# A change to a kernel

A Trainium2 kernel in raw Bass. Each change is traced through the code before it is run; then its result is given, and at the end why.

## The inputs

From the reference program:

~~~python
kernel_name = 'mk_conv_attn_hybrid_d4_conv_nchw128_r4_6cc230'
~~~

The reference program's inputs, by name, type and shape:

~~~text
x: float32 [32, 32, 16, 16]
L0_conv_g: float32 [32]
L0_conv_w_qkv: float32 [384, 32]
L0_conv_mem_kv: float32 [2, 4, 32, 4]
L0_conv_w_out: float32 [32, 128]
L0_conv_b_out: float32 [32]
L1_conv_weight_comp: float32 [32, 169]
L1_conv_kpe: float32 [1, 1, 51, 51]
L2_attn_v_matrix: float32 [4, 8, 1, 32, 32]
L2_attn_q_matrix: float32 [4, 8, 1, 32, 32]
L2_ffn_router_w: float32 [32, 8]
L2_ffn_router_b: float32 [8]
L2_ffn_expert_w: float32 [8, 32, 32]
L2_ffn_expert_b: float32 [8, 32]
L3_attn_Wq: float32 [32, 32]
L3_attn_bq: float32 [32]
L3_attn_Wk: float32 [32, 32]
L3_attn_bk: float32 [32]
L3_attn_Wv: float32 [32, 32]
L3_attn_bv: float32 [32]
L3_attn_Wu: float32 [32, 64]
L3_attn_bu: float32 [64]
L3_attn_pos_w: float32 [1023]
L3_attn_ln_gamma: float32 [64]
L3_attn_ln_beta: float32 [64]
L3_attn_Wf: float32 [64, 32]
L3_attn_bf: float32 [32]
L3_ffn_ffn_w1: float32 [33, 19, 32, 128]
L3_ffn_ffn_b1: float32 [33, 19, 128]
L3_ffn_ffn_w2: float32 [33, 19, 128, 32]
L3_ffn_ffn_b2: float32 [33, 19, 32]
L3_ffn_wq: float32 [33, 19, 32, 32]
L3_ffn_wk: float32 [33, 19, 32, 32]
L3_ffn_wv: float32 [33, 19, 32, 32]
L3_ffn_wo: float32 [33, 19, 32, 32]
L3_ffn_attn_mask: bool [33, 19]
L3_ffn_ffn_mask: bool [33, 19]
~~~

## The kernel

This version passes the check below. Parts that the changes do not touch are left out, as marked.

~~~python
import concourse.bass as bass
import numpy as np
from concourse import mybir
from contextlib import ExitStack
F32 = mybir.dt.float32
BF16 = mybir.dt.bfloat16
I32 = mybir.dt.int32
ALU = mybir.AluOpType
ACT = mybir.ActivationFunctionType
AXX = mybir.AxisListType.X
B, C, H, W = 32, 32, 16, 16
N = H * W
J, G = 4, 8
S = N // 128
COLS = G * N
CH = 512
NCH = COLS // CH
# ... lines 18 to 27 left out
E = 8
# ... lines 29 to 38 left out
        mm = pe.matmul(m.ps[32 * q:32 * q + 32, bank, 0:NQ], m.gather[:, g, :],
                       sq[:, g * N + q * NQ:g * N + (q + 1) * NQ], start=first, stop=final)
# ... lines 41 to 57 left out
def keep_busy(pe, m, bank, n, what=None):
    t = m.lasting if what is None else what
    for _ in range(n):
        pe.matmul(m.ps[:, bank, :], t[:, 0:128], t[:, 0:CH], start=True, stop=True)
def token_norm(m, sem, name, parts, outs, eps, mean_w, gamma=None, ready=None):
# ... lines 63 to 72 left out
    ps = m.ps
    sq = [m.tmpA, m.tmpB]
# ... lines 75 to 126 left out
def linear_attention(nc, m, sem, d):
    ps = m.ps
# ... lines 129 to 131 left out
    xn, ek, qt, qf = m.tmpA, m.ek, m.qtok, m.r0
# ... lines 133 to 178 left out
    added = sem("la_added")
# ... lines 180 to 193 left out
    with nc.Block() as block:
        @block.tensor
        def _(pe):
            pe.wait_ge(m.tables_loaded, 16 * 2)
            for g in range(G):
# ... lines 199 to 202 left out
                mm = gather_squares(pe, m, 4, m.tmpB, g, g == 0, g == G - 1)
# ... lines 204 to 243 left out
            def query_transposes(u):
# ... lines 245 to 249 left out
                for j in range(J):
                    mm = pe.transpose(ps[:, 7 - u % 2, j * 128:(j + 1) * 128], qt[:, u, j, :], m.ident[:, :])
# ... lines 252 to 287 left out
            pe.transpose(ps[0:MEM, 5, 0:128], m.kem[:, :], m.ident[:, :]).then_inc(mem_ready, 1)
# ... lines 289 to 325 left out
        def _(dve):
# ... lines 327 to 332 left out
            for g in range(BY_ACT, G):
                c = slice(g * N, (g + 1) * N)
                dve.tensor_tensor(m.tmpB[:, c], m.z[:, c], m.z[:, c], ALU.mult).then_inc(squared_v, 1)
# ... lines 336 to 375 left out
            def invert_sums(u):
                dve.wait_ge(qexp_done, u + 1)
                dve.tensor_reduce(by_head(q_stat(m.qsum, u)), q_unit(u), AXX, ALU.add).then_inc(qsum_ready, 1)
                dve.wait_ge(qsum_ready, u + 1)
                dve.reciprocal(q_stat(m.qinv, u), q_stat(m.qsum, u)).then_inc(qinv_ready, 1)
            def sum_context(n):
                bank, b0, b1 = W2_BANKS[n]
                dve.wait_ge(w2_ready, n + 1)
                dve.tensor_tensor(m.w2sum[:, b0:b1, :], ps[:, bank, 0:(b1 - b0) * 33].rearrange("p (b c) -> p b c", c=33),
                                  m.kmem[:, b0:b1, :], ALU.add).then_inc(w2_summed, 1)
# ... lines 386 to 411 left out
            dve.tensor_tensor(m.w2[:, :, :], m.w2sum[:, :, 0:C],
                              m.ksum[:, :, None].broadcast_to([128, B, C]), ALU.mult).then_inc(w2_scaled, 1)
            for k in range(NCH):
                c = slice(k * CH, (k + 1) * CH)
                dve.wait_ge(out_ready, k + 1)
                dve.scalar_tensor_tensor(m.x[:, c], ps[:, k, :], m.bout[:, 0:1], m.x[:, c],
                                         ALU.add, ALU.add).then_inc(added, 1)
        @block.scalar
        def _(act):
            for g in range(BY_ACT):
                c = slice(g * N, (g + 1) * N)
                act.activation(m.tmpB[:, c], m.x[:, c], ACT.Square, bias=m.shift8[:, g:g + 1],
# ... lines 424 to 428 left out
            def copy_values(u):
                i = u % RND
                act.activation(m.vtok1[u][:, :, :, 0:C],
                               ps[:, 4:8, i * 128:(i + 1) * 128].rearrange("p j (h c) -> p j h c", h=HEADS),
                               ACT.Copy).then_inc(v_copied, 1)
# ... lines 434 to 440 left out
            def copy_queries(u):
                g, s = divmod(u, S)
                act.wait_ge(qt_ready, u + 1)
                act.activation(qf[:, :, :].rearrange("p (j g) n -> p j g n", j=J)[:, :, g, s * 128:(s + 1) * 128],
                               ps[:, 7 - u % 2, :].rearrange("p (j n) -> p j n", j=J), ACT.Copy).then_inc(qt_copied, 1)
# ... lines 446 to 477 left out
        def _(sp):
# ... lines 479 to 485 left out
            sp.wait_ge(classes, CLASSES)
            sp.dma_start(m.scratch_w, m.wclass[:, :, :]).then_inc(m.classes_stored, 16)
            sp.wait_ge(m.classes_stored, 16)
            for half, dst in enumerate((m.bl, m.br)):
                for q in range(8):
                    src = bass.AP(tensor=m.scratch_w.tensor, offset=m.scratch_w.offset + (q + half) * (2 * R + 1),
                                  ap=[[1, W], [CLASSES * (2 * R + 1), C], [1, W]])
                    sp.dma_start(dst[16 * q:16 * q + 16, :, :], src).then_inc(m.loaded_classes, 16)
        @block.gpsimd
        def _(pool):
            built = sem("la_pool")
            pool.wait_ge(m.lasting_loaded, 16 * 2)
            pool.tensor_copy(m.identb[:, :], m.ident[:, :]).then_inc(built, 1)
            pool.memset(m.memvo[:, :, C:C + 1], 1.0).then_inc(built, 1)
            pool.memset(m.kparts[:, :, :], 0.0).then_inc(built, 1)
            for u in range(UN):
                last = pool.memset(m.vtok1[u][:, :, :, C:C + 1], 1.0)
            last.then_inc(ones_set, 1)
            pool.wait_ge(m.early_loaded, 16)
            wc = m.wcomp[:, :].rearrange("c (a b) -> c a b", a=CONV_P)
            for q, (lo, hi) in enumerate(CLASS_SPANS):
                n = hi - lo + 1
                pool.tensor_copy(m.wclass[:, :, R - hi:R - lo + 1],
                                 wc[:, CLASS0:CLASS0 + CLASSES, CLASS0 + q:CLASS0 + q + 1]
                                 .broadcast_to([C, CLASSES, n])).then_inc(classes, 1)
            km = m.kmax[:, :].rearrange("p (j g) -> p j g", j=J)
            left = m.kleft[:, :].rearrange("p (j g) -> p j g", j=J)
            part = [m.kparts[:, :, i:3 * G:3] for i in range(3)]
            pool.wait_ge(built, 3)
            pool.wait_ge(km_ready, 1)
            pool.tensor_copy(part[0], km).then_inc(parts, 1)
            pool.wait_ge(parts, 1)
            pool.tensor_tensor(left, km, part[0], ALU.subtract).then_inc(parts, 1)
            pool.wait_ge(parts, 2)
            pool.tensor_copy(part[1], left).then_inc(parts, 1)
            pool.wait_ge(parts, 3)
            pool.tensor_tensor(part[2], left, part[1], ALU.subtract).then_inc(parts, 1)
            pool.wait_ge(f_done, 1)
            pool.wait_ge(w2mem_copied, 1)
            for half in range(2):
                g = slice(half * G // 2, (half + 1) * G // 2)
                pool.tensor_tensor(m.kmem[:, half * B // 2:(half + 1) * B // 2, :].rearrange("p (g j) c -> p g j c", j=J),
                                   m.kfac[:, :].rearrange("p (j g) -> p g j", j=J)[:, g, :].unsqueeze(3)
                                   .broadcast_to([128, G // 2, J, 33]),
                                   m.w2mem[:, None, None, :].broadcast_to([128, G // 2, J, 33]),
                                   ALU.mult).then_inc(memterm, 1)
            for u in range(UN):
                pool.wait_ge(qinv_ready, u + 1)
                pool.tensor_tensor(q_unit(u), q_unit(u), by_head(q_stat(m.qinv, u)).unsqueeze(3)
                                   .broadcast_to([128, J, HEADS, DH]), ALU.mult).then_inc(qnorm_done, 1)
def peripheral_convolution(nc, m, sem, d):
    ps = m.ps
    zt = m.tmpA
    T = m.big
    yt_ready = sem("cv_zt_ready")
    yt_copied = sem("cv_zt_copied")
    t_ready = sem("cv_t_ready")
    t_copied_a = sem("cv_t_copied_a")
    t_copied_v = sem("cv_t_copied_v")
    turned = sem("cv_turned")
    turned_copied = sem("cv_turned_copied")
    made = sem("cv_made")
# ... lines 548 to 555 stand in the diff
    norm = second_norm(m, sem, d)
    order = [(t, by_act) for i in range(HR) for t, by_act in ((i, False), (HR + i, True), (H + i, False))]
    made_by = [[n for n, (_, by_act) in enumerate(order) if by_act == who] for who in (True, False)]
    def source(t):
        return (1, t) if t < HR else (0, t - HR)
# ... lines 561 to 574 stand in the diff
            norm.sp(sp)
            sp.wait_ge(turned_copied, 1)
            last = d.pos_w.shape[0] - 1
# ... lines 578 to 595 stand in the diff
            pe.matmul(ps[:, 4, :], m.exchange[:, :], m.kmat_rev[:, :, :].rearrange("p s n -> p (s n)"),
                      start=True, stop=True).then_inc(turned, 1)
            keep_busy(pe, m, 7, 5)
            for q in range(NCH):
                pe.wait_ge(norm.done, 2 * (q + 1))
                for i in range(4):
                    t = 4 * q + i
                    mm = pe.transpose(ps[:, q, i * 128:(i + 1) * 128], m.z[:, t * 128:(t + 1) * 128], m.ident[:, :])
                mm.then_inc(yt_ready, 1)
            pe.wait_ge(norm.cast, 6)
            pe.wait_ge(norm.left, 4)
            for w, (t, _) in enumerate(order):
                half, y = source(t)
                if w < 4:
                    pe.wait_ge(yt_copied, w + 1)
                else:
                    wait_tile(pe, w - 4)
                for i in range(3):
                    mm = pe.matmul(ps[:, w % 4, :], m.onehot[half][:, (R - y) * W:(R - y + 8) * W], m.bparts[half][:, i, :],
                                   start=(i == 0), stop=(i == 2))
                mm.then_inc(t_ready, 1)
            for n in range(NT - 4, NT):
                wait_tile(pe, n)
# ... lines 619 to 624 stand in the diff
                for step, half in (("own", 0), ("shared", 0), ("shared", 1), ("own", 1)):
                    for cc in range(4):
                        c = 4 * ci + cc
                        o = ps[32 * cc:32 * cc + 32, (4 + ci) % 8, 0:N]
                        lhsT = zt[:, half * G * 128 + c:(half + 1) * G * 128:C]
                        if step == "own":
                            first = HR * (1 - half)
                            rhs = T[:, first:first + H, :].rearrange("p y (c x) -> p y c x", c=C)[:, :, c, :]
                            mm = pe.matmul(o, lhsT, rhs, start=(half == 0), stop=(half == 1))
                        else:
# ... lines 635 to 642 stand in the diff
            for q in range(NCH):
                act.wait_ge(yt_ready, q + 1)
                act.activation(zt[:, :].rearrange("p (s g x) -> p g s x", s=S, g=G)[:, 2 * q:2 * q + 2],
                               ps[:, q, :].rearrange("p (g s x) -> p g s x", g=2, s=S),
                               ACT.Copy).then_inc(yt_copied, 1)
# ... lines 648 to 663 stand in the diff
            for spent in m.spent[0]:
                pool.sem_clear(spent)
        @block.vector
        def _(dve):
            norm.dve(dve)
            dve.wait_ge(turned, 1)
            dve.tensor_copy(m.kmat[:, :, :].rearrange("p s n -> p (s n)"), ps[:, 4, :]).then_inc(turned_copied, 1)
            dve.wait_ge(turned_copied, 1)
            for w in made_by[1]:
                t = order[w][0]
                half, y = source(t)
                dve.wait_ge(t_ready, w + 1)
                dve.tensor_tensor(T[:, t, :].rearrange("p (c x) -> p c x", c=C),
                                  ps[:, w % 4, :].rearrange("p (c x) -> p c x", c=C),
                                  m.kmat[:, half, None, y * W:(y + 1) * W].broadcast_to([128, C, W]),
                                  ALU.add).then_inc(t_copied_v, 1)
# ... lines 680 to 689 stand in the diff
    HALVES = range(2)
    GH = G // 2
    def pair(name):
        return [sem(f"lt_{name}_{hf}") for hf in HALVES]
    zt_ready = sem("lt_zt_ready")
    zt_copied = sem("lt_zt_copied")
    g_ready = pair("g_ready")
    g_masked = pair("g_masked")
    p_ready = pair("p_ready")
    p_copied = pair("p_copied")
    m_ready = pair("m_ready")
    a_made = pair("a_made")
    abd_made = pair("abd_made")
    r_ready = pair("r_ready")
    r_copied = pair("r_copied")
    wt_ready = pair("wt_ready")
    wt_copied = pair("wt_copied")
    wbd_made = pair("wbd_made")
    w_ready = pair("w_ready")
    w_copied = pair("w_copied")
    out_ready = sem("lt_out_ready")
    added = sem("lt_added")
    gbd, abd = m.gbd, m.abd
    def half(t, hf):
        return t[:, GH * hf:GH * hf + GH]
    def bank_mw(hf):
        return ps[:, 4 + 2 * hf, 0:GH * 32]
    def bank_rg(hf):
        return ps[:, 5 + 2 * hf, 0:GH * 32]
    def by_batch(t):
        return t.rearrange("p (g d) -> p g d", g=GH)
    def spread(dve, dst, src):
        return dve.tensor_tensor(dst.rearrange("p g (j c) -> p g j c", j=J),
                                 src.unsqueeze(2).broadcast_to([128, GH, J, 32]),
                                 m.blkone[:, :].rearrange("p (j c) -> p j c", j=J).unsqueeze(1)
                                 .broadcast_to([128, GH, J, 32]), ALU.mult)
    norm = token_norm(m, sem, "ln1", [m.x], [m.z], EPS_T, m.blkmean)
    with nc.Block() as block:
        @block.tensor
        def _(pe):
            norm.pe(pe)
            for q in range(NCH):
                pe.wait_ge(norm.done, max(q + 1, BANKS_FREE))
                for i in range(4):
                    t = 4 * q + i
                    mm = pe.transpose(ps[:, q, i * 128:(i + 1) * 128], m.z[:, t * 128:(t + 1) * 128], m.ident[:, :])
                mm.then_inc(zt_ready, 1)
            for g in range(G):
                if g % 2 == 0:
                    pe.wait_ge(zt_copied, g // 2 + 1)
                for s in range(S):
                    t = 2 * g + s
                    mm = pe.matmul(ps[:, 5 + 2 * (g // GH), (g % GH) * 128:(g % GH) * 128 + 128],
                                   zt[:, t * 128:(t + 1) * 128], zt[:, t * 128:(t + 1) * 128],
                                   start=(s == 0), stop=(s == S - 1))
                if g % GH == GH - 1:
                    mm.then_inc(g_ready[g // GH], 1)
            for L in range(LAYERS):
                for hf in HALVES:
                    pe.wait_ge(g_masked[hf], L + 1)
                    for g in range(GH * hf, GH * hf + GH):
                        mm = pe.matmul(ps[:, g // 2, (g % 2) * 256:(g % 2) * 256 + 256], gbd[:, g, :],
# ... lines 752 to 780 left out
            for hf in HALVES:
                pe.wait_ge(wbd_made[hf], 1)
                for g in range(GH):
                    mm = pe.transpose(ps[:, hf, g * 128:(g + 1) * 128], half(abd, hf)[:, g, :], m.ident[:, :])
# ... lines 785 to 797 left out
        def _(dve):
# ... lines 799 to 803 left out
            for L in range(LAYERS):
                for hf in HALVES:
# ... lines 806 to 808 left out
                    dve.scalar_tensor_tensor(half(m.amat, hf), by_batch(bank_mw(hf)), 1.0 / (N * ZHEADS),
                                             m.ident32[:, None, :].broadcast_to([128, GH, 32]),
                                             ALU.mult, ALU.add).then_inc(a_made[hf], 1)
# ... lines 812 to 823 left out
            for k in range(NCH):
                c = slice(k * CH, (k + 1) * CH)
                dve.wait_ge(out_ready, k + 1)
                dve.tensor_tensor(m.x[:, c], m.x[:, c], ps[:, (2, 3, 4, 6)[k], :], ALU.add).then_inc(added, 1)
        @block.scalar
        def _(act):
            norm.act(act)
            for q in range(NCH):
                act.wait_ge(zt_ready, q + 1)
                act.activation(zt[:, q * CH:(q + 1) * CH], ps[:, q, :], ACT.Copy).then_inc(zt_copied, 1)
            for L in range(LAYERS):
                for q in range(NCH):
                    hf = q // (NCH // 2)
                    act.wait_ge(p_ready[hf], NCH // 2 * L + q % (NCH // 2) + 1)
                    act.activation(m.pmat[:, 2 * q:2 * q + 2, :].rearrange("p g d -> p (g d)"), ps[:, q, :],
                                   ACT.Copy).then_inc(p_copied[hf], 1)
                for hf in HALVES:
                    if L < LAYERS - 1:
                        act.wait_ge(r_ready[hf], L + 1)
                        act.activation(half(m.rmat, hf), by_batch(bank_rg(hf)), ACT.Copy).then_inc(r_copied[hf], 1)
                    act.wait_ge(wt_ready[hf], L + 1)
                    act.activation(half(m.wt, hf), by_batch(bank_mw(hf)), ACT.Copy).then_inc(wt_copied[hf], 1)
def mixture_of_experts(nc, m, sem):
    ps = m.ps
# ... lines 848 to 859 left out
    added = sem("me_added")
# ... lines 861 to 866 left out
    with nc.Block() as block:
        @block.tensor
        def _(pe):
# ... lines 870 to 876 left out
            keep_busy(pe, m, 7, 14)
# ... lines 878 to 893 left out
            for q in range(NW // J):
# ... lines 895 to 897 left out
                if grp == 0:
                    if k >= 2:
                        pe.wait_ge(added, k - 1)
# ... lines 901 to 914 left out
        def add(dve, k):
            c = slice(k * CH, (k + 1) * CH)
            dve.wait_ge(out_ready, 2 * (k + 1))
            dve.tensor_tensor(m.x[:, c], m.x[:, c], ps[:, 6 + k % 2, :], ALU.add).then_inc(added, 1)
        @block.vector
        def _(dve):
# ... lines 921 to 931 left out
            step(dve.tensor_tensor(l, lots(ps[:, 0, :]), m.rb[:, None, :].broadcast_to(bc), ALU.add))
# ... lines 933 to 938 left out
            step(dve.scalar_tensor_tensor(k, one, -3.0e38, l, ALU.mult, ALU.add))
# ... lines 940 to 944 left out
            step(dve.tensor_tensor(sel, sel, one, ALU.add))
            dve.wait_ge(exp_done, 1)
            step(dve.tensor_tensor(sel, sel, lots(m.elg), ALU.mult))
            step(dve.tensor_reduce(st[:, 1, :], sel, AXX, ALU.add))
# ... lines 949 to 960 left out
            for w in range(NW):
# ... lines 962 to 967 left out
                if w % E == E - 1 and k >= 1:
                    add(dve, k - 1)
            add(dve, NCH - 1)
        @block.scalar
        def _(act):
# ... lines 973 to 976 left out
            for h in range(2):
                act.wait_ge(gt_ready, h + 1)
                act.activation(m.gt[:, h * 1024:(h + 1) * 1024], gt_ps[:, h * 1024:(h + 1) * 1024],
                               ACT.Copy).then_inc(gt_copied, 1)
# ... lines 981 to 985 left out
def squared_attention(nc, m, sem):
    ps = m.ps
    z = m.z
    vm = m.vm
    vtok = m.tmpA
    exact = [m.tmpB, m.rstd]
# ... lines 992 to 1017 left out
    with nc.Block() as block:
        @block.tensor
        def _(pe):
# ... lines 1021 to 1034 left out
            def scores(u0):
# ... lines 1036 to 1043 left out
                for s in range(S):
                    at = g * N + s * 128
                    for u in (u0, u0 + 1):
                        for k in range(2):
                            rows = rows_of(2 * order[u][2] + k)
                            mm = pe.matmul(ps[:, 2 * (u % 3) + k, s * N:N + s * 128], k_[rows, at:at + 128],
                                           m.qm[rows, h, at:(g + 1) * N], start=True, stop=True)
# ... lines 1051 to 1083 left out
        def _(dve):
# ... lines 1085 to 1090 left out
            def copy_out(g):
                dve.wait_ge(pv_ready, UG * (g + 1))
                dve.tensor_copy(m.sapa[:, :, g * N:(g + 1) * N],
                                ps[:, 6 + g % 2, :].rearrange("p (i n) -> p i n", i=2)).then_inc(pv_copied, 1)
# ... lines 1095 to 1097 left out
            for k in range(NCH):
                dve.wait_ge(v_ready, k + 1)
                dve.tensor_tensor(vtok[:, k * CH:(k + 1) * CH].rearrange("p (a d) -> p a d", d=32),
                                  ps[:, NCH + k, :].rearrange("p (a d) -> p a d", d=32),
                                  m.bv[:, None, :].broadcast_to([128, 16, 32]), ALU.add).then_inc(v_biased, 1)
            for u in range(NU):
# ... lines 1104 to 1115 left out
                if u % UG == UG - 1 and u > UG:
                    copy_out(u // UG - 1)
            copy_out(G - 1)
        @block.scalar
        def _(act):
# ... lines 1121 to 1137 left out
            def spread_values(first, end):
                act.wait_ge(v_done, end)
                t = slice(4 * J * first, 4 * J * end)
                for h in range(AH):
                    c = slice(AHD * h, AHD * (h + 1))
                    act.activation(vm[:, t, h, c], vtok[:, first * CH:end * CH].rearrange("p (t d) -> p t d", d=32)[:, :, c],
                                   ACT.Copy).then_inc(v_spread, 1)
# ... lines 1145 to 1172 left out
    last_norm = token_norm(m, sem, "ln4", [m.x], [m.h], EPS_T, m.blkmean,
                           ready=lambda eng, k: eng.wait_ge(summed, NCH + k + 1))
# ... lines 1175 to 1188 left out
    def run_dve(dve, first):
        norm.dve(dve)
        for w, (i, part) in enumerate(both):
            for k in range(NCH):
# ... lines 1193 to 1195 left out
                dve.scalar_tensor_tensor(part[:, c], ps[:, 4 * w + k, :], m.bu[:, i:i + 1], part[:, c],
                                         ALU.add, ALU.mult).then_inc(gated, 1)
        for k in range(NCH):
            c = slice(k * CH, (k + 1) * CH)
            dve.tensor_tensor(m.x[:, c], m.x[:, c], z[:, c], ALU.add).then_inc(summed, 1)
        for k in range(NCH):
# ... lines 1202 to 1204 left out
            dve.tensor_tensor(m.x[:, c], m.x[:, c], m.tmpB[:, c], ALU.add).then_inc(summed, 1)
        last_norm.dve(dve, first)
    def run_act(act):
        norm.act(act)
        for k in range(NCH):
            act.wait_ge(f_ready, k + 1)
            act.activation(m.tmpB[:, k * CH:(k + 1) * CH], ps[:, k, :], ACT.Relu,
# ... lines 1212 to 1216 left out
def next_codes(dve, m, made, prod, n=0):
# ... lines 1218 to 1222 left out
    dve.scalar_tensor_tensor(m.nextcode[:, :], m.revop[:, :], float(SPAN), m.nextcode[:, :],
                             ALU.mult, ALU.add).then_inc(made, 1)
    dve.wait_ge(made, n + 3)
    return n + 3
def routed_blocks(nc, m, sem):
    ps = m.ps
# ... lines 1229 to 1231 left out
    ut, vtok = m.tmpA, m.tmpB
# ... lines 1233 to 1237 left out
    added = sem("rb_added")
# ... lines 1239 to 1256 left out
    def state(eng, name, regs, p):
        eng.wait_ge(go[name], 1)
        eng.reg_load(regs, m.state[0:1, 4 * p:4 * p + 3])
        eng.sem_clear(go[name])
    def running(eng, regs):
        return eng.snap(regs[0]) < NB
    def in_turns(eng, regs, body, turns=2, first=0):
        def others(i):
            with eng.If(running(eng, regs)):
# ... lines 1266 to 1268 left out
        with eng.While(lambda: running(eng, regs)):
# ... lines 1270 to 1275 left out
    def wait_relu(eng, sg, r):
        if r in RELU_A:
            eng.wait_ge(sg["relu_a"], RELU_A.index(r) + 1)
        else:
            eng.wait_ge(sg["relu_v"], RELU_V.index(r) + 1)
    def registers(eng, name):
        return [eng.alloc_register(f"{name}_{r}") for r in ("step", "op", "code")]
    with nc.Block() as block:
        @block.sync
        def _(sp):
# ... lines 1286 to 1306 left out
            for k in range(NCH):
                sp.wait_ge(added, k + 1)
# ... lines 1309 to 1312 left out
        def _(pe):
# ... lines 1314 to 1503 left out
            keep_busy(pe, m, 0, 3)
# ... lines 1505 to 1510 left out
        def _(act):
            regs = registers(act, "act")
            def body(p):
                sg = sets[p]
                def attention():
                    for k, bank in enumerate((4, 5, 7, 6)):
                        act.wait_ge(sg["u_ready"], k + 1)
                        act.activation(ut[:, k * CH:(k + 1) * CH], ps[:, bank, :], ACT.Copy).then_inc(sg["u_copied"], 1)
                    def copy_values(k, bank):
                        act.wait_ge(sg["vt_ready"], k + 1)
                        act.activation(vtok[:, k * CH:(k + 1) * CH], ps[:, bank, :], ACT.Copy).then_inc(sg["vt_copied"], 1)
                    copy_values(0, 4)
                    act.wait_ge(sg["m_ready"], 1)
                    act.activation(m.mrow[:, 0, :], m_ps, ACT.Copy).then_inc(sg["m_copied"], 1)
                    copy_values(1, 5)
                    def keep(g):
                        act.wait_ge(sg["pv_ready"], g + 1)
                        act.activation(m.yz[:, g, :], ps[:, 6, :], ACT.Copy).then_inc(sg["y_kept"], 1)
# ... lines 1529 to 1578 left out
            act.activation(m.warm[:, :], m.eps[0:1, 0:1], ACT.Copy).then_inc(finished, 1)
# ... lines 1580 to 1622 left out
        def _(dve):
            regs = registers(dve, "dve")
            def choose(p, again=True, row=None, read=None):
# ... lines 1626 to 1640 left out
                step(dve.tensor_scalar(m.packed[:, :], sc[:, 1:2], -1.0, float((TOP + 1) * SPAN - 1),
                                       ALU.mult, ALU.add))
# ... lines 1643 to 1653 left out
                dve.tensor_scalar(m.lim[:, :], st[:, 0:1], -128.0, float(SPAN - 1 - 128), ALU.mult,
                                  ALU.add).then_inc(ctl, 1)
# ... lines 1656 to 1660 left out
            def body(p):
# ... lines 1662 to 1693 left out
                def feed_forward():
# ... lines 1695 to 1697 left out
                    def relu(r):
# ... lines 1699 to 1701 left out
                        dve.tensor_scalar(hidden_pair(r), ps[:, up_pair(r), :], m.b1[:, p:p + 1], 0.0, ALU.add,
# ... lines 1703 to 1726 left out
            for k in range(NCH):
                c = slice(k * CH, (k + 1) * CH)
                dve.tensor_tensor(m.x[:, c], m.x[:, c], h[:, c], ALU.add).then_inc(added, 1)
def place(nc, m, ctx):
    def sb(name, shape, dt=F32):
        return ctx.enter_context(nc.sbuf_tensor(name, shape, dt))
    m.ps = ctx.enter_context(nc.psum_tensor("ps", [128, 8, CH], F32))
    R_ = sb("R", [128, 4 * B * N])
    P_ = sb("P", [128, 2 * COLS])
    Q_ = sb("Q", [128, 2 * COLS])
    m.x = sb("x", [128, COLS])
    m.z = sb("z", [128, COLS])
    m.tmpA = sb("tmpA", [128, COLS])
    m.tmpB, m.rstd = Q_[:, 0:COLS], Q_[:, COLS:2 * COLS]
    def view(at, names, dims, dt=F32, base=R_):
# ... lines 1742 to 1752 left out
    r = B * N
    m.r0, m.r1, m.r2, m.r3 = (view(i * r, "", [B, N]) for i in range(4))
# ... lines 1755 to 1762 left out
    m.kleft = view(at, "", [B], base=P_); at += B
# ... lines 1764 to 1770 left out
    m.kfac = view(at, "", [B], base=P_); at += B
    m.kmem = view(0, "", [B, 33], base=Q_)
    m.w2sum = view(B * 33, "", [B, 33], base=Q_)
    m.big = view(0, "", [H + H // S, CH])
    m.co = view(3 * r + 4608, "", [C // 4, N])
# ... lines 1776 to 1785 left out
    at = 3 * r + COLS + 1024
    m.ew4 = view(at, "", [E // 4, C])
    m.zrep = view(r, "", [J, COLS])
    m.sele = view(3 * r + 4608 + COLS, "", [E, 128], BF16)
# ... lines 1790 to 1798 left out
    m.gt = view(at, "", [COLS], BF16); at += COLS // 2
    m.gz = view(2 * r, "", [8, CH])
    m.vm = view(2 * r, "", [G * S * J, AH, 32])
    m.qm = view(0, "", [AH, COLS])
    m.att = view(3 * r, "", [8, 2, 3 * 128])
    m.sapa = view(r, "", [2, COLS])
    m.sa, m.pa = m.sapa[:, 0, :], m.sapa[:, 1, :]
    m.h = view(0, "", [COLS])
# ... lines 1807 to 1817 left out
        for dims in dims_of:
# ... lines 1819 to 1827 left out
    (m.ident, m.blkone, m.causal, m.headmask, m.ident32, m.rank, m.jmask, m.rb, m.ebrep, m.bv, m.gam,
# ... lines 1829 to 1832 left out
    m.gather = sb("gather", [128, G, B])
# ... lines 1834 to 1836 left out
    m.blkmean64 = sb("blkmean64", [128, 128])
    m.sele32 = view(3 * r + 7168, "", [E, 128])
    m.ones32 = sb("ones32", [128, 32])
    m.eps = sb("eps", [128, 2])
    m.gs = sb("gs", [128, 1])
    m.small = sb("small", [128, 4])
    m.warm = sb("warm", [1, 1])
    m.bst = sb("bst", [128, 6 * G])
    m.bag = sb("bag", [128, 2 * G])
    m.std8 = sb("std8", [128, G])
    m.inv8 = sb("inv8", [128, G])
    m.shift8 = sb("shift8", [128, G])
    m.kmax = sb("kmax", [128, B])
    m.ksum = sb("ksum", [128, B])
    m.qmax, m.qsum, m.qinv = (m.z[:, i * 256:(i + 1) * 256] for i in range(3))
    m.w2 = view(0, "", [B, C], base=P_)
    m.wclass = view(COLS + 512, "", [CLASSES, 2 * R + 1], base=Q_)[0:C]
    m.bl = view(3072, "", [C, W], base=P_)
    m.br = view(3072 + CH, "", [C, W], base=P_)
    m.bparts = (view(0, "", [3, CH], BF16, base=P_), view(3 * r + 3200, "", [3, CH], BF16))
    m.onehot = (view(3 * r + 3200 + 768, "", [23 * W], BF16), view(3 * r + 3200 + 768 + 192, "", [23 * W], BF16))
    m.kmat = view(2 * CH, "", [S, N], base=P_)
    m.ebpart = sb("ebpart", [128, 3, C], BF16)
    m.ebbd = sb("ebbd", [128, 3, 128], BF16)
    m.relt = sb("relt", [128, S, N])
    m.kmat_rev = m.relt
    at = COLS + 12 * N + 6 * CH + 2 * N
    m.cprod = view(at, "", [NB + 1, NOPS])[0:1]
    m.sabd = view(at + 1024, "", [128])
    m.vobd = view(at + 1152, "", [128])
    m.wsm = [view(at + 1280 + 512 * p, "", [4, 128])[0:C] for p in range(2)]
    m.w1 = [view(160 * p, "", [HID], base=m.early) for p in range(2)]
    m.w2f = [view(160 * p + 128, "", [C], base=m.early) for p in range(2)]
    m.b1 = sb("b1", [128, 2])
    m.b2 = sb("b2", [128, 2])
    m.state = sb("state", [1, 8], I32)
    m.packed = sb("packed", [1, 1], I32)
    m.ztok = sb("ztok", [128, 1])
    m.ckey = sb("ckey", [1, NOPS])
    m.nextcode = sb("nextcode", [1, NOPS])
    m.ht = sb("ht", [C, C])
    m.ro = sb("ro", [1, NOPS])
    m.rs = sb("rs", [1, NB + 1])
    m.codes = view(COLS + 1024, "", [NB + 1, NOPS], base=P_)[0:1]
    m.masks = view(3 * r + 1792, "", [2, NB * NOPS], I32)[0:1]
    m.maskf = view(2 * r + 5120, "", [NB * NOPS])[0:1]
    m.base = view(2 * r + 5120, "", [NB + 1, NOPS])[0:1]
    m.maskaf = view(2 * r + 5120 + 1024, "", [NB * NOPS])[0:1]
    m.csc = sb("csc", [1, 8])
    m.lim = sb("lim", [1, 1])
def toeplitz_rows(tensor_ap, first, row_step, dims):
    return bass.AP(tensor=tensor_ap.tensor, offset=tensor_ap.offset + first, ap=[[row_step, dims[0]]] + dims[1])
def load_first(nc, m, sem, d):
    x_loaded = [sem(f"ld_x_loaded_{k}") for k in range(NCH)]
    set_up = sem("ld_set_up")
    stats = sem("gn0_stats")
    moments = sem("gn0_moments")
    std = sem("gn0_std")
    inv = sem("gn0_inv")
    shift = sem("gn0_shift")
    cleared = sem("gn0_cleared")
    with nc.Block() as block:
# ... lines 1899 to 1905 stand in the diff
            for k in range(NCH):
                sp.dma_start(m.x[:, k * CH:(k + 1) * CH].rearrange("p (g n) -> p g n", g=2),
                             src[:, 2 * k:2 * k + 2, :]).then_inc(x_loaded[k], 16)
            sp.dma_start(m.gather[:, :, :], d.gather).then_inc(m.tables_loaded, 16)
            sp.dma_start(m.scatter[:, :, :], d.scatter).then_inc(m.tables_loaded, 16)
            sp.dma_start(m.early[:, :], d.early).then_inc(m.early_loaded, 16)
            sp.dma_start(m.lasting[:, :], d.lasting).then_inc(m.lasting_loaded, 16)
            sp.dma_start(m.lsel32[:, :], d.atab).then_inc(m.lasting_loaded, 16)
        @block.gpsimd
        def _(pool):
            pool.memset(m.tmpA[:, 0:CH], 0.0).then_inc(cleared, 1)
            pool.memset(m.eps[:, 0:1], EPS_GN).then_inc(set_up, 1)
            pool.memset(m.eps[:, 1:2], EPS_A).then_inc(set_up, 1)
            pool.memset(m.ones32[:, :], 1.0).then_inc(set_up, 1)
            pool.memset(m.lim[:, :], float(SPAN)).then_inc(set_up, 1)
        @block.scalar
        def _(act):
            act.wait_ge(set_up, 4)
            act.activation(m.warm[:, :], m.eps[0:1, 0:1], ACT.Sqrt)
            act.wait_ge(moments, G)
            act.activation(m.std8[:, :], m.bag[:, 1:2 * G:2], ACT.Sqrt, bias=m.eps[:, 0:1]).then_inc(std, 1)
        @block.vector
        def _(dve):
            for g in range(G):
                if g % 2 == 0:
                    dve.wait_ge(x_loaded[g // 2], 16)
                dve.bn_stats(m.bst[:, 6 * g:6 * g + 6], m.x[:, g * N:(g + 1) * N]).then_inc(stats, 1)
            for g in range(G):
                dve.wait_ge(stats, g + 1)
                dve.bn_aggr(m.bag[:, 2 * g:2 * g + 2], m.bst[:, 6 * g:6 * g + 6]).then_inc(moments, 1)
            dve.wait_ge(std, 1)
            dve.reciprocal(m.inv8[:, :], m.std8[:, :]).then_inc(inv, 1)
            dve.wait_ge(inv, 1)
            dve.wait_ge(moments, G)
            dve.scalar_tensor_tensor(m.shift8[:, :], m.bag[:, 0:2 * G:2], -1.0, m.inv8[:, :],
                                     ALU.mult, ALU.mult).then_inc(shift, 1)
def second_norm(m, sem, d):
    stats = sem("gn1_stats")
    moments = sem("gn1_moments")
    std = sem("gn1_std")
    inv = sem("gn1_inv")
    done = sem("gn1_done")
    cast = sem("l2_cast")
    left = sem("l2_left")
    rest = [t[:, :, :].rearrange("p c x -> p (c x)") for t in (m.bl, m.br)]
    def run_sp(sp):
        sp.dma_start(m.qv[:, :], d.qv).then_inc(m.loaded, 16)
        sp.dma_start(m.ew4[:, :, :], d.ew4).then_inc(m.loaded, 16)
        sp.dma_start(m.sele32[:, :, :], d.sele).then_inc(m.loaded, 16)
        sp.dma_start(m.masks[:, :, :], d.masks).then_inc(m.loaded, 16)
    def run_dve(dve):
        for g in range(G):
            dve.bn_stats(m.bst[:, 6 * g:6 * g + 6], m.x[:, g * N:(g + 1) * N]).then_inc(stats, 1)
        for g in range(G):
            dve.wait_ge(stats, g + 1)
            dve.bn_aggr(m.bag[:, 2 * g:2 * g + 2], m.bst[:, 6 * g:6 * g + 6]).then_inc(moments, 1)
        dve.wait_ge(std, 1)
        dve.reciprocal(m.inv8[:, :], m.std8[:, :]).then_inc(inv, 1)
        dve.wait_ge(inv, 1)
        dve.wait_ge(moments, G)
        for g in range(G):
            c = slice(g * N, (g + 1) * N)
            dve.tensor_scalar(m.z[:, c], m.x[:, c], m.bag[:, 2 * g:2 * g + 1], m.inv8[:, g:g + 1],
                              ALU.subtract, ALU.mult).then_inc(done, 1)
    def run_act(act):
        for s, t in enumerate((m.ol, m.orr)):
            act.activation(m.onehot[s][:, :], t[:, :], ACT.Copy).then_inc(cast, 1)
        act.wait_ge(m.loaded_classes, 16 * 16)
        for s in range(2):
            act.activation(m.bparts[s][:, 0, :], rest[s], ACT.Copy).then_inc(cast, 1)
        act.wait_ge(moments, G)
        act.activation(m.std8[:, :], m.bag[:, 1:2 * G:2], ACT.Sqrt, bias=m.eps[:, 0:1]).then_inc(std, 1)
        for s in range(2):
            act.wait_ge(left, s + 1)
            act.activation(m.bparts[s][:, 1, :], rest[s], ACT.Copy).then_inc(cast, 1)
    def run_pool(pool):
        pool.wait_ge(m.loaded_classes, 16 * 16)
        for s in range(2):
            pool.wait_ge(cast, s + 3)
            pool.tensor_tensor(rest[s], rest[s], m.bparts[s][:, 0, :], ALU.subtract).then_inc(left, 1)
        for s in range(2):
            pool.wait_ge(cast, s + 5)
            pool.tensor_tensor(m.bparts[s][:, 2, :], rest[s], m.bparts[s][:, 1, :], ALU.subtract).then_inc(left, 1)
    norm = Mem()
    norm.sp, norm.dve, norm.act, norm.pool = run_sp, run_dve, run_act, run_pool
    norm.done, norm.cast, norm.left = done, cast, left
    return norm
def prepare(dve, m, made):
    n = 0
    def step(ins):
        nonlocal n
        ins.then_inc(made, 1)
        n += 1
        dve.wait_ge(made, n)
    dve.wait_ge(m.loaded, 16 * 4)
    step(dve.tensor_scalar(m.blkmean[:, :], m.blkone[:, :], 1.0 / C, None, ALU.mult))
    step(dve.tensor_scalar(m.blkmean64[:, :], m.blkone[:, :], 0.5 / C, None, ALU.mult))
    for i in range(3):
        step(dve.tensor_copy(m.ebpart[:, i, :], m.ebrep[:, :]))
        step(dve.tensor_tensor(m.ebrep[:, :], m.ebrep[:, :], m.ebpart[:, i, :], ALU.subtract))
        step(dve.tensor_tensor(m.ebbd[:, i, :].rearrange("p (j c) -> p j c", j=J),
                               m.ebpart[:, i, None, :].broadcast_to([128, J, C]),
                               m.jmask[:, :, None].broadcast_to([128, J, C]), ALU.mult))
    step(dve.tensor_copy(m.sele[:, :, :], m.sele32[:, :, :]))
    step(dve.tensor_copy(m.wt[:, :, :], m.ident32[:, None, :].broadcast_to([128, G, 32])))
    cd = m.codes[:, 0:NB, :].rearrange("a s o -> a (s o)")
    step(dve.memset(m.codes[:, NB:NB + 1, :], 1.0))
    step(dve.tensor_copy(cd, m.masks[:, 1, :]))
    step(dve.tensor_copy(m.maskf[:, :], m.masks[:, 0, :]))
    step(dve.tensor_tensor(m.maskaf[:, :], m.maskf[:, :], cd, ALU.mult))
    step(dve.scalar_tensor_tensor(cd, m.maskf[:, :], 3.0, cd, ALU.mult, ALU.add))
    step(dve.scalar_tensor_tensor(cd, m.maskaf[:, :], -2.0, cd, ALU.mult, ALU.add))
    bc = [1, NB + 1, NOPS]
    base = m.base[:, :, :]
    step(dve.tensor_scalar(m.ro[:, :], m.revop[:, :], 4.0, float(SPAN - 1 - TOP * 4 - TOP * 128), ALU.mult, ALU.add))
    step(dve.tensor_scalar(m.rs[:, :], m.revstep[:, :], 128.0, None, ALU.mult))
    step(dve.tensor_tensor(base, m.rs[:, :].unsqueeze(2).broadcast_to(bc), m.ro[:, None, :].broadcast_to(bc), ALU.add))
    step(dve.tensor_tensor(base, base, m.codes[:, :, :], ALU.subtract))
    step(dve.scalar_tensor_tensor(m.codes[:, :, :], m.codes[:, :, :], 0.5, base, ALU.is_gt, ALU.mult))
    next_codes(dve, m, made, base, n)
def conv_attn_hybrid(nc, d):
    m = Mem()
# ... lines 2028 to 2034 stand in the diff
        m.tables_loaded = ctx.enter_context(nc.semaphore("tables_loaded"))
        m.early_loaded = ctx.enter_context(nc.semaphore("early_loaded"))
        m.lasting_loaded = ctx.enter_context(nc.semaphore("lasting_loaded"))
        m.loaded = ctx.enter_context(nc.semaphore("loaded"))
        m.loaded_classes = ctx.enter_context(nc.semaphore("loaded_classes"))
        m.classes_stored = ctx.enter_context(nc.semaphore("classes_stored"))
        m.loaded_kpe = ctx.enter_context(nc.semaphore("loaded_kpe"))
        sems = []
        def held(stack):
            def sem(name):
                sems.append(stack.enter_context(nc.semaphore(name)))
                return sems[-1]
            return sem
        early = ctx.enter_context(ExitStack())
        sem = held(early)
        load_first(nc, m, sem, d)
        linear_attention(nc, m, sem, d)
        m.spent = [list(sems)]
        sems.clear()
        middle = ctx.enter_context(ExitStack())
        sem = held(middle)
        peripheral_convolution(nc, m, sem, d)
        m.spent.append(list(sems))
        sems.clear()
        late = ctx.enter_context(ExitStack())
        sem = held(late)
        linear_transformer(nc, m, sem)
        m.spent.append(list(sems))
        sem = held(ctx)
        early.close()
        middle.close()
        mixture_of_experts(nc, m, sem)
        late.close()
        squared_attention(nc, m, sem)
        routed_blocks(nc, m, sem)
def constants():
    import numpy as np
    p = np.arange(128)
    f = np.float32
    out = {"ident": np.eye(128, dtype=f),
           "blkone": (p[:, None] // 32 == p[None, :] // 32).astype(f),
           "causal": (p[:, None] <= p[None, :]).astype(f),
           "exchange": np.eye(128, dtype=f)[::-1],
           "ident32": (p[:, None] % 32 == np.arange(32)[None, :]).astype(f),
           "rank": np.broadcast_to(np.arange(E, 0, -1), (128, E)).astype(f),
           "hcol": (p[:, None] % 32 // AHD == np.arange(AH)[None, :]).astype(f),
           "revop": (64 - np.arange(NOPS))[None, :].astype(f),
           "revstep": (64 - np.arange(NB + 1))[None, :].astype(f)}
    part, j, e = p // 32, p // E % J, p % E
    live = part < 3
    out["jmask"] = (live[:, None] & (j[:, None] == np.arange(J))).astype(f)
    q = np.arange(2 * J)
    out["sele"] = (live[:, None, None] & (j[:, None, None] == q[None, :, None] // 2)
                   & (e[:, None, None] == 4 * (q[None, :, None] % 2) + p // C)).astype(f)
    b = np.arange(B)
    own = (p[:, None] // C == b[None, :] % J)[:, None, :] & (b[None, None, :] // J == np.arange(G)[None, :, None])
    out["gather"] = own.astype(f)
    out["scatter"] = np.tile(own.transpose(2, 1, 0), (QN, 1, 1)).astype(f)
    out["headmask"] = np.broadcast_to(np.arange(32)[None, :] // AHD == np.arange(AH)[:, None],
                                      (128, AH, 32)).astype(f)
    r = p % 32
    sel = (r[:, None] // 3 == np.arange(G))[:, :, None] & np.ones(128, bool)
# ... lines 2097 to 2106 left out
def kernel(**inputs):
# ... lines 2108 to 2119 left out
    def rows(t, n=128):
# ... lines 2121 to 2131 left out
    lasting = [c["ident"], c["blkone"], c["causal"], c["headmask"].reshape(128, -1), c["ident32"], c["rank"],
               c["jmask"], rows(a["L2_ffn_router_b"]), np.tile(eb, (128 // E, 1)), rows(a["L3_attn_bv"]),
# ... lines 2134 to 2138 left out
               diagonal(wf[C:]), rows(c["revop"]), rows(c["revstep"]), c["hcol"]]
    z_mats = [a["L2_attn_" + n].reshape(LAYERS * ZHEADS, 32, 32).transpose(0, 2, 1)
              for n in ("q_matrix", "v_matrix")]
    arrays = {
        "x": a["x"].reshape(B, C, N),
# ... lines 2144 to 2163 left out
    for k, v in arrays.items():
        vars(d)[k] = nc.dram_tensor("in_" + k, v.shape, mybir.dt.from_np(v.dtype), kind="ExternalInput").ap()
    d.out = nc.dram_tensor("out_0", (B, C, N), F32, kind="ExternalOutput").ap()
    conv_attn_hybrid(nc, d)
    r = run_bass_kernel_spmd(nc, [{"in_" + k: v for k, v in arrays.items()}], core_ids=[0])
    return r.results[0]["out_0"].reshape(B, C, H, W)
~~~

## The check

Each version is built for the chip and then run in the instruction-level simulator with its race detector on. The run must end, and the outputs must be finite and agree with the reference within bounds. A version can fail by a data race, a semaphore race, a deadlock, NaN or inf, wrong values, a read of memory that it has not written, or a refusal by the build. The simulator fills memory that was never written with NaN and refuses most reads of bytes that still belong to an earlier tile. The race detector takes semaphore waits and drains, with what follows from them, as order. Queue order serves between TensorE's matmuls and transposes, except in the row-tile case below; on another engine it does not order a compute instruction's write after an earlier compute instruction's read, whatever the distance. It also counts as data races, when nothing orders them, two engines on one PSUM bank and 32-partition quadrant, reads included; two matmuls from different row tiles of one tiling mode into one bank and quadrant; and two Pool instructions in which different Q7 cores both read or both write the same 16 partitions, the cores being counted from each operand's start partition. A wait on an engine's compute instruction covers its earlier compute instructions. Most reads of SBUF or PSUM bytes last written under another tensor's name are refused, padding included.

## Change 1, to the kernel above

~~~diff
--- before.py
+++ after.py
@@ -548,8 +548,10 @@
     rel_loaded = sem("cv_rel_loaded")
     out_ready = sem("cv_out_ready")
     out_copied = sem("cv_out_copied")
-    out_stored = [sem(f"cv_out_stored_{h}") for h in range(2)]
-    out_loaded = sem("cv_out_loaded")
+    token_ready = sem("cv_token_ready")
+    token_copied_a = sem("cv_token_copied_a")
+    token_copied_v = sem("cv_token_copied_v")
+    back_ready = sem("cv_back_ready")
     added = sem("cv_added")
     HR = H // S
     NT = H + HR
@@ -561,14 +563,10 @@
     def wait_tile(eng, n):
         who = 0 if order[n][1] else 1
         eng.wait_ge((t_copied_a, t_copied_v)[who], made_by[who].index(n) + 1)
-    def store(eng, h, cc):
-        dst = m.scratch_x.rearrange("b (ci cc) n -> cc b ci n", cc=4)[cc]
-        eng.dma_start(dst[:, 4 * h:4 * h + 4, :], m.co[32 * cc:32 * cc + 32, 4 * h:4 * h + 4, :])\
-            .then_inc(out_stored[h], 16)
-    def reload(eng, h, j):
-        eng.dma_start(m.tmpB[32 * j + 16 * h:32 * j + 16 * h + 16, :].rearrange("p (g n) -> p g n", g=G),
-                      m.scratch_x.rearrange("(g j) c n -> j c g n", j=J)[j][16 * h:16 * h + 16])\
-            .then_inc(out_loaded, 16)
+    LAST = C // 4 - 1
+    token = m.z[:, 0:COLS].rearrange("p (s ci q) -> p s ci q", s=S, ci=C // 4)
+    def token_half(ci, s):
+        return ps[:, (4 + ci) % 8, N + s * 128:N + (s + 1) * 128]
     with nc.Block() as block:
         @block.sync
         def _(sp):
@@ -578,18 +576,6 @@
             for s in range(S):
                 sp.dma_start(m.relt[:, s, :], toeplitz_rows(d.pos_w, last - (N - 1) - 128 * s - 127, 1,
                                                             (128, [[1, N]]))).then_inc(rel_loaded, 16)
-            sp.wait_ge(out_copied, 4)
-            for cc in range(4):
-                store(sp, 0, cc)
-            sp.wait_ge(out_stored[0], 4 * 16)
-            for j in range(J):
-                reload(sp, 0, j)
-            sp.wait_ge(out_copied, 8)
-            for cc in range(2):
-                store(sp, 1, cc)
-            sp.wait_ge(out_stored[1], 4 * 16)
-            for j in range(2):
-                reload(sp, 1, j)
         @block.tensor
         def _(pe):
             pe.wait_ge(m.loaded_kpe, 16 * S * HR)
@@ -619,6 +605,11 @@
             pe.wait_ge(rel_loaded, 16 * S)
             pe.matmul(ps[:, 5, :], m.exchange[:, :], m.relt[:, :, :].rearrange("p s n -> p (s n)"),
                       start=True, stop=True).then_inc(turned, 1)
+            def tokens_in_rows(ci):
+                pe.wait_ge(out_copied, ci + 1)
+                for s in range(S):
+                    mm = pe.transpose(token_half(ci, s), m.co[:, ci, s * 128:(s + 1) * 128], m.ident[:, :])
+                mm.then_inc(token_ready, 1)
             for ci in range(C // 4):
                 if ci == 1:
                     pe.wait_ge(turned_copied, 2)
@@ -635,8 +626,18 @@
                             cols = slice(half * HR * W, (half + 1) * HR * W)
                             pe.matmul(o[:, cols], lhsT, m.kmat[:, half, cols], start=False, stop=False)
                 mm.then_inc(out_ready, 1)
-            pe.wait_ge(out_copied, 1)
-            keep_busy(pe, m, 4, 11)
+                if ci >= 1:
+                    tokens_in_rows(ci - 1)
+            tokens_in_rows(LAST)
+            pe.wait_ge(token_copied_a, LAST + 1)
+            pe.wait_ge(token_copied_v, 1)
+            for k in range(NCH):
+                for i in range(4):
+                    g, s = 2 * k + i // 2, i % 2
+                    rows = token[:, s, :, :].rearrange("p ci (cc g j) -> p g j ci cc", cc=4, g=G)[:, g]
+                    mm = pe.transpose(ps[:, 4 + k, i * 128:(i + 1) * 128], rows, m.ident[:, :])
+                mm.then_inc(back_ready, 1)
+            keep_busy(pe, m, 3, 2)
         @block.scalar
         def _(act):
             norm.act(act)
@@ -648,16 +649,21 @@
             for w in made_by[0]:
                 act.wait_ge(t_ready, w + 1)
                 act.activation(T[:, order[w][0], :], ps[:, w % 4, :], ACT.Copy).then_inc(t_copied_a, 1)
-            for ci in range(C // 4):
+            def copy_out(ci):
                 act.wait_ge(out_ready, ci + 1)
                 act.activation(m.co[:, ci, :], ps[:, (4 + ci) % 8, 0:N],
                                ACT.Copy).then_inc(out_copied, 1)
-            act.wait_ge(out_copied, 8)
-            for cc in range(2, 4):
-                store(act, 1, cc)
-            act.wait_ge(out_stored[1], 4 * 16)
-            for j in range(2, J):
-                reload(act, 1, j)
+            copy_out(0)
+            for ci in range(C // 4):
+                if ci < LAST:
+                    copy_out(ci + 1)
+                act.wait_ge(token_ready, ci + 1)
+                if ci < LAST:
+                    act.activation(token[:, :, ci, :],
+                                   ps[:, (4 + ci) % 8, N:2 * N].rearrange("p (s q) -> p s q", s=S),
+                                   ACT.Copy).then_inc(token_copied_a, 1)
+                else:
+                    act.activation(token[:, 0, ci, :], token_half(ci, 0), ACT.Copy).then_inc(token_copied_a, 1)
         @block.gpsimd
         def _(pool):
             norm.pool(pool)
@@ -680,10 +686,12 @@
             dve.wait_ge(turned, 2)
             dve.tensor_copy(m.relt[:, :, :].rearrange("p s n -> p (s n)"), ps[:, 5, :]).then_inc(turned_copied, 1)
             prepare(dve, m, made)
-            dve.wait_ge(out_loaded, 8 * 16)
+            dve.wait_ge(token_ready, LAST + 1)
+            dve.tensor_copy(token[:, 1, LAST, :], token_half(LAST, 1)).then_inc(token_copied_v, 1)
             for k in range(NCH):
                 c = slice(k * CH, (k + 1) * CH)
-                dve.tensor_tensor(m.x[:, c], m.x[:, c], m.tmpB[:, c], ALU.add).then_inc(added, 1)
+                dve.wait_ge(back_ready, k + 1)
+                dve.tensor_tensor(m.x[:, c], m.x[:, c], ps[:, 4 + k, :], ALU.add).then_inc(added, 1)
 def linear_transformer(nc, m, sem):
     ps = m.ps
     zt = m.tmpA
@@ -1899,7 +1907,7 @@
         @block.tensor
         def _(pe):
             pe.wait_ge(cleared, 1)
-            keep_busy(pe, m, 7, 8, m.tmpA)
+            keep_busy(pe, m, 7, 6, m.tmpA)
         @block.sync
         def _(sp):
             src = d.x.rearrange("(g j) c n -> (j c) g n", j=J)
@@ -2028,7 +2036,6 @@
     with ExitStack() as ctx:
         place(nc, m, ctx)
         m.scratch_w = nc.dram_tensor("scratch_w", [C, CLASSES, 2 * R + 1], F32, kind="Internal").ap()
-        m.scratch_x = nc.dram_tensor("scratch_x", [B, C, N], F32, kind="Internal").ap()
         m.d_out = d.out
         m.d_atab = d.atab
         m.d_small, m.d_w1, m.d_w2, m.d_b1, m.d_b2 = d.small4, d.w1, d.w2, d.b1, d.b2
~~~

### Trace

1. The diff, hunk by hunk.
   - Semaphores: `cv_out_stored_0/1` and `cv_out_loaded` go; `cv_token_ready`, `cv_token_copied_a`, `cv_token_copied_v` and `cv_back_ready` come.
   - `store` and `reload` go; `LAST` = 7, `token` (a view of `m.z`, 2 x 8 x 128 columns) and `token_half` (columns 256:384 or 384:512 of bank (4+ci)%8) come.
   - SP: the DRAM round trip and its waits go.
   - PE: `tokens_in_rows(ci)` is defined.
   - PE: it is called one trip late, then 16 transposes go into banks 4..7; the warming matmuls move from bank 4 to bank 3.
   - ACT: `copy_out` runs one trip ahead, and copies of `token` follow.
   - DVE: one copy of the last token half, then adds from PSUM instead of `m.tmpB`.
   - `load_first`: 6 warming matmuls instead of 8.
   - `scratch_x` goes.

2. Semaphore names: three leave and four arrive, a net gain of one. Each new one has one incrementing engine: PE for `token_ready` and `back_ready`, ACT for `token_copied_a`, DVE for `token_copied_v`. None is cleared in the printed lines. No two engines' increments can meet one wait.

3. Does the loop deadlock? First trips: PE runs the matmuls of ci=0 (bank 4) and ci=1 (bank 5, after `turned_copied` 2), then `tokens_in_rows(0)` waits `out_copied` 1. ACT runs `copy_out(0)`, `copy_out(1)` (`out_ready` 2), then waits `token_ready` 1. PE reaches that without needing anything later from ACT. Middle: at PE's ci=4, `tokens_in_rows(3)` waits `out_copied` 4, which ACT's trip 2 has supplied through `copy_out(3)` after `out_ready` 4. Last: `tokens_in_rows(7)` waits `out_copied` 8, from ACT's trip 6; ACT's trip 7 then waits `token_ready` 8. DVE's copy waits the same value. No cycle forms.

4. Do the token transposes damage an accumulation in the same bank? The convolution of ci fills columns 0:256 of bank (4+ci)%8, closed before `out_ready`. The transposes write columns 256:512 after `out_copied` ci+1, when that group has been read. The next group is in another bank. A cleared written-bit harms nothing, and the second transpose overwrites disjoint columns.

5. Are the banks free at first use? ci=0..3 take banks 4..7, and ci=4..7 take banks 0..3. The loop `for n in range(NT - 4, NT)` waits for the last T tiles in banks 0..3. Bank 4's reader, the `kmat` copy, precedes DVE's tile copies, which PE waits for. Bank 5 is held until `turned_copied` 2. Bank 7 only had PE's warming matmuls, ordered by the TensorE queue. Closed.

6. ACT against PE within the loop. While ACT reads bank (5+ci)%8 in `copy_out(ci+1)`, PE may write tokens to bank (4+ci)%8 and the matmuls of ci+2 to bank (6+ci)%8. These are distinct banks. The token read of bank (4+ci)%8 follows `token_ready` ci+1, after which PE leaves that bank alone until the end. No collision.

7. `token` in `m.z`. ACT's first write there follows ACT's waits for `yt_ready` 1..4, which cover PE's transposes of `m.z`, which in turn waited on `norm.done` 8. Earlier reads and writes of `m.z` in this block are therefore ordered. Every column is written: ci=0..6 both halves and ci=7 half 0 by ACT, ci=7 half 1 by DVE.

8. The last token has two readers. ACT, in its trip 7:
   `act.activation(token[:, 0, ci, :], token_half(ci, 0), ACT.Copy)`
   and DVE:
   `dve.tensor_copy(token[:, 1, LAST, :], token_half(LAST, 1))`.
   Bank: (4+7)%8 = 3 for both. ACT reads columns 256:384 and DVE reads columns 384:512, both on partitions 0..127, hence all four quadrants. Does anything order them? ACT has waited `token_ready` 8; DVE has waited `dve.wait_ge(token_ready, LAST + 1)`, also 8. Before it, DVE waits only for `turned` and `made` within the printed end of its queue, and it never waits `token_copied_a`. ACT never waits `token_copied_v`. The long `prepare` on DVE gives time but no semaphore edge to ACT's read. The Trainium skill's PSUM page says that two different engines on one bank and quadrant collide, ScalarE read with VectorE read and disjoint columns included. The check counts this as a data race. This suspicion does not close.

9. The back transposes. PE waits `token_copied_a` 8 and `token_copied_v` 1, so all token reads of banks 4..7 and of bank 3 are over. For k=0, i=0: g=0, s=0, and `rows` indexes q = 32cc + 4g + j as (j, ci, cc). Output row j*32 + 4ci + cc is the (j c) layout of `m.x`, and columns g*256 + s*128 match bank 4+k. For k=3, i=3: g=7, s=1, bank 7, columns 384:512, also right. The stationary operand has three free dims with steps 1, 128 and 32, all inside the partition's row. The Trainium skill's SBUF page describes operands as 4-D tensor layouts, which this fits.

10. DVE's adds: `back_ready` k+1 precedes the read of bank 4+k, while PE writes a later bank or bank 3. These are distinct. The final `keep_busy(pe, m, 3, 2)` comes after bank 3's readers are waited for. Whatever the next block's barrier does is as it was for the earlier PSUM users.

11. Removed parts: `scratch_x` has no printed user left, and `m.tmpB` loses only the reload that fed the replaced add. `keep_busy(..., 6, m.tmpA)` only shortens a warming run over memset bytes.

12. Weighing: control flow, indexing and values come out right, and the order on SBUF holds. The one open place is bank 3, where ScalarE and VectorE both become eligible at `token_ready` 8 with no edge between them. Since the detector goes by semaphore order, it should be met on every schedule. The forecast is a PSUM bank conflict between the two halves of the last token copy.

Verdict before the run: it fails with a data race (chance of passing: 5 in 100).

### Result

The version was refused by the build.

~~~text
AssertionError: matmul: the stationary operand (lhsT) lowers to [[2048, 128], [1, 4], [32, 32]], which must be a [K, M] pattern with exactly one free dimension (got 3 dims including the partition dim); slice or rearrange lhsT so its free dims merge (the compiler back end: "RHS AP can only have one free dimension")
  line 2174, in kernel: conv_attn_hybrid(nc, d)
  line 2063, in conv_attn_hybrid: peripheral_convolution(nc, m, sem, d)
  line 579, in peripheral_convolution: @block.tensor
  line 638, in _: mm = pe.transpose(ps[:, 4 + k, i * 128:(i + 1) * 128], rows, m.ident[:, :])
~~~

## Trying a fix

The message says a stationary operand may have one free dimension. `rows` reads `token` stored as (s, ci, q), q = 32cc + 4g + j, so its (j, ci, cc) order has steps 1, 128, 32 and counts 4, 8, 4. The message folds (ci, cc) into [32, 32], since 4 x 32 = 128; [2048, 128] is the partition dim. Change 1's `token` layout set it off. With one transpose per tile kept, the repair must give 128 evenly stepped columns. Storing (s, g, j, ci, cc) does so, since the copies' outputs may have several free dims, as the `zt` copy has. Step 8's fault also stands: ACT and DVE both read bank 3 after `token_ready` 8. DVE therefore also waits for `token_copied_a` 8. The other new transposes read plain 128-column slices.

~~~diff
--- before.py
+++ after.py
@@ -565,5 +565,5 @@
         eng.wait_ge((t_copied_a, t_copied_v)[who], made_by[who].index(n) + 1)
     LAST = C // 4 - 1
-    token = m.z[:, 0:COLS].rearrange("p (s ci q) -> p s ci q", s=S, ci=C // 4)
+    token = m.z[:, 0:COLS].rearrange("p (s r ci cc) -> p s ci cc r", s=S, ci=C // 4, cc=4)
     def token_half(ci, s):
         return ps[:, (4 + ci) % 8, N + s * 128:N + (s + 1) * 128]
@@ -635,5 +635,5 @@
                 for i in range(4):
                     g, s = 2 * k + i // 2, i % 2
-                    rows = token[:, s, :, :].rearrange("p ci (cc g j) -> p g j ci cc", cc=4, g=G)[:, g]
+                    rows = m.z[:, (s * G + g) * 128:(s * G + g + 1) * 128]
                     mm = pe.transpose(ps[:, 4 + k, i * 128:(i + 1) * 128], rows, m.ident[:, :])
                 mm.then_inc(back_ready, 1)
@@ -660,9 +660,10 @@
                 act.wait_ge(token_ready, ci + 1)
                 if ci < LAST:
-                    act.activation(token[:, :, ci, :],
-                                   ps[:, (4 + ci) % 8, N:2 * N].rearrange("p (s q) -> p s q", s=S),
+                    act.activation(token[:, :, ci, :, :],
+                                   ps[:, (4 + ci) % 8, N:2 * N].rearrange("p (s cc r) -> p s cc r", s=S, cc=4),
                                    ACT.Copy).then_inc(token_copied_a, 1)
                 else:
-                    act.activation(token[:, 0, ci, :], token_half(ci, 0), ACT.Copy).then_inc(token_copied_a, 1)
+                    act.activation(token[:, 0, ci, :, :], token_half(ci, 0).rearrange("p (cc r) -> p cc r", cc=4),
+                                   ACT.Copy).then_inc(token_copied_a, 1)
         @block.gpsimd
         def _(pool):
@@ -688,5 +689,7 @@
             prepare(dve, m, made)
             dve.wait_ge(token_ready, LAST + 1)
-            dve.tensor_copy(token[:, 1, LAST, :], token_half(LAST, 1)).then_inc(token_copied_v, 1)
+            dve.wait_ge(token_copied_a, LAST + 1)
+            dve.tensor_copy(token[:, 1, LAST, :, :], token_half(LAST, 1).rearrange("p (cc r) -> p cc r", cc=4))\
+                .then_inc(token_copied_v, 1)
             for k in range(NCH):
                 c = slice(k * CH, (k + 1) * CH)
~~~

Each back transpose now reads 128 contiguous columns at (8s + g) * 128, whose index is 32j + 4ci + cc, the row order of `m.x`. The copies write steps 1024, 1 and 32: three free dims, as many as the `zt` copy has. The added DVE wait separates the two reads of bank 3 and closes no cycle, since ACT never waits for `token_copied_v`. The remaining risk is a fault that the refusal hid in left-out lines, which leaves passing likely. Chance of passing: 87 in 100.

The patched version passed the check.

The run confirms that the refusal is gone and that the patched version passes, though not on a chip. Storing the token with each back transpose's 128 columns contiguous leaves one free dimension, which removes the refused operand, and the new layout keeps the change's purpose. The steps 1024, 1 and 32 are those of the copies for ci = 0 to 6; the two half copies for ci = 7 write only steps 1 and 32. The added DVE wait gives up the overlap of the two last half copies. No run tested that wait alone, so its need is argued, not proven. It leaves the `token_ready` wait before it redundant.

## Why change 1 failed

The rule comes from the build's message: a stationary operand has exactly one free dimension after merging. Before the change, `store` and `reload` did this reordering by DMA through `m.scratch_x` and the add took `m.tmpB`, so no matmul operand had to be permuted for it. For the two readers the rule is the check's: two engines on one PSUM bank and 32-partition quadrant need an order, reads included.

On a chip. The build refuses this version, so no program exists and nothing reaches a chip.

The trace in hindsight. Step 9 visited the very line and passed it. It wrote "The stationary operand has three free dims with steps 1, 128 and 32" and took a description of operands in general as permission for the stationary one. It also did not merge the dims, which leaves two: still one too many. Step 12's "The one open place is bank 3" fails for the same reason, and the verdict forecast a data race where the build refused the kernel.

The printed code gave a hint. The stationary operands printed in full have one free dim, as `m.z[:, t * 128:(t + 1) * 128]`, `qt[:, u, j, :]` and the stepped `zt[:, half * G * 128 + c:(half + 1) * G * 128:C]`, while the many-dim view of `T` is the moving operand.

Step 8's data race was never run, since the build refused the version first. The patched version orders the two reads with `dve.wait_ge(token_copied_a, LAST + 1)`, so its pass does not show whether the race would have been reported. Step 8's list of DVE waits leaves out `turned_copied`, `t_ready`, `m.loaded` and those of the norm, but none of them orders ACT's last read.

To carry over. When a change feeds a rearranged view to a matmul or transpose as the stationary operand, merge its dims by step and count and check that one free dim is left, instead of relying on a general operand layout.
